# A change to a kernel

A Trainium2 kernel in raw Bass. Each change is traced through the code before it is run; then its result is given, and at the end why.

## The inputs

From the reference program:

~~~python
kernel_name = 'mk_hybrid_d2_jaxref_r8_9fb59e'
~~~

The reference program's inputs, by name, type and shape:

~~~text
L0_attn_a_x: float32 [8, 512, 128]
L0_attn_a_Wq: float32 [128, 128]
L0_attn_a_bq: float32 [128]
L0_attn_a_Wk: float32 [128, 128]
L0_attn_a_bk: float32 [128]
L0_attn_a_Wv: float32 [128, 128]
L0_attn_a_bv: float32 [128]
L0_attn_b_Wq: float32 [128, 128]
L0_attn_b_bq: float32 [128]
L0_attn_b_Wk: float32 [128, 128]
L0_attn_b_bk: float32 [128]
L0_attn_b_Wv: float32 [128, 128]
L0_attn_b_bv: float32 [128]
L0_attn_b_Wo: float32 [128, 128]
L0_attn_b_bo: float32 [128]
L0_attn_b_rel_table: float32 [255, 8]
L0_ffn_fast_b: float32 [16, 16]
L0_ffn_w_fc: float32 [512, 128]
L0_ffn_w_proj: float32 [128, 512]
L0_ffn_u: float32 [512, 16]
L0_ffn_v: float32 [16, 128]
L0_ffn_gate: float32 []
L1_attn_a_Wq: float32 [64, 64]
L1_attn_a_Wk: float32 [64, 64]
L1_attn_a_Wv: float32 [64, 64]
L1_attn_a_Wo: float32 [128, 64]
L1_attn_a_bo: float32 [128]
L1_attn_b_w_in: float32 [384, 128]
L1_attn_b_b_in: float32 [384]
L1_attn_b_w_out: float32 [128, 128]
L1_attn_b_b_out: float32 [128]
L1_ffn_W_base: float32 [128, 128]
L1_ffn_b_base: float32 [128]
L1_ffn_W_enc: float32 [8, 128, 32]
L1_ffn_b_enc: float32 [8, 32]
L1_ffn_W_dec: float32 [8, 32, 128]
L1_ffn_b_dec: float32 [8, 128]
L1_ffn_W_down: float32 [8, 128, 64]
L1_ffn_b_down: float32 [8, 64]
L1_ffn_W_up: float32 [8, 64, 128]
L1_ffn_b_up: float32 [8, 128]
L1_ffn_connected_idx: int32 [8]
~~~

## The kernel

This version passes the check below. Parts that the changes do not touch are left out, as marked.

~~~python
from contextlib import ExitStack
import concourse.bass as bass
from concourse import mybir
ALU = mybir.AluOpType
ACT = mybir.ActivationFunctionType
AX = mybir.AxisListType
F32 = mybir.dt.float32
BF16 = mybir.dt.bfloat16
I32 = mybir.dt.int32
P = 128
B, T, E = 8, 512, 128
NT = T // P
H = 16
HG, HPG = 4, 4
HT = T // 2
QU = 4
NU = HG * 2 * QU
COLS = HPG * HT // QU
POS, FULL, WINDOW = 0, 1, 2
DHEAD = (8, 4, 8)
A_UNITS = (((0, 0, 1), (1, 1, 2)), ((2, 0, 3),), ((3, 0, 4),))
RING = 3
HID = 512
FT = HID // P
RANK = 16
NA, AH, AR = 8, 32, 64
MAXLEN = 128
NREL = 2 * MAXLEN - 1
IB = 64
TAPS = 4
DELTAS = (192, 128, 64, 0, -64, -128)
RTL = 512
RWC = DELTAS[0] + TAPS - 1 + P + MAXLEN
ROWS = 64
SLOTS_Q = (0, 1, 2, 0, 1, 0)
SLOTS_K = (0, 0, 0, 1, 1, 2)
VC = 16
PREP_AT = 0
NEG = -1e30
EPS = 1e-5
PACK = AR + E + 1
PREP_SECTIONS = (
# ... lines 43 to 45 left out
SECTIONS = (
# ... lines 47 to 53 left out
OFF = {}
WCOLS = 0
# ... lines 56 to 58 left out
PREP_COLS = 0
for _name, _cols in PREP_SECTIONS:
    OFF[_name] = (WCOLS + PREP_COLS, _cols)
    PREP_COLS += _cols
MISC = frozenset(("turnx", "a_v", "a_q", "a_k", "a_out", "proj_v", "proj_q", "proj_k", "spread", "weigh", "renorm", "unturn",
                  "outproj", "hidden", "ffn_out", "enc", "dec", "total", "down", "up"))
LAGS = {"norm_a": 1, "norm_b": 1, "norm_c": 1, "newton": 0.5, "normalise": 0.5, "turnx": 3, "rest": 0, "ffn_out": 4, "down": 3}
DVE_LINKS = {"norm_a": NT, "norm_b": NT, "norm_c": 4, "newton": 3, "rest": 1, "a_out": 1, "renorm": 1, "bias": 1, "pick": 1, "select": 1}
POOL_LINKS = {"rest": 1}
class Event:
    def __init__(self, kind, args, counts):
        self.kind, self.args, self.c = kind, args, counts
def banks_of(u):
    return 2 if u[0] == "mha" and u[1] != WINDOW else 1
class Section:
    def __init__(self, base, trips=1):
        self.base, self.trips, self.c, self.events, self.marks = dict(base), trips, {}, [], {}
        self.filled = []
    def add(self, kind, *args):
        c = self.c
        if kind == "shift":
            c["banks"] = c.get("banks", 0) + banks_of(args)
        for k, n in ((kind, 1), ("misc", int(kind in MISC)), ("dve", DVE_LINKS.get(kind, 0)),
                     ("pool", POOL_LINKS.get(kind, 0))):
            if n:
                c[k] = c.get(k, 0) + n
        self.events.append(Event(kind, args, dict(c)))
    def after(self):
        return {k: self.base.get(k, 0) + self.trips * self.c.get(k, 0) for k in set(self.base) | set(self.c)}
def norm_events(x):
    return [("norm_a", x), ("norm_b",), ("norm_c",)] + [("newton", i) for i in range(3)] + [("normalise", x)]
def head_events(b):
    ffn = [*norm_events("xa"), ("turnx", "xnT")]
    ffn += [("hidden", t) for t in range(FT)] + [("ffn_out", "xa")]
    norm = [*norm_events("xa"), ("turnx", "xnT0")]
    first = [("load", b), *norm_events("xin"), ("turnx", "xnT"),
             ("a_v",), ("a_q",), ("a_k",)]
    return first, ffn + norm + proj_events(POS) + [("repeat", 0), ("spread", 0, 0), ("spread", 0, 1)]
def proj_events(a):
    return [("proj_q", a), ("proj_k", a), ("rest", a), ("proj_v", a), ("middle", a), ("low", a)]
def out_events(a, src, dst):
    return [("bias", a, src, dst), ("unturn", a), ("outproj", a, dst)]
def routed_events(x):
    ev = [*norm_events(x), ("turnx", "xnT")]
    ev += [("enc", 0), ("enc", 1)] + [("dec", n) for n in range(NA)] + [("total",)]
    ev += [("pick", n) for n in range(1, 9)] + [("select", n) for n in range(NA - 1)] + [("selected",), ("down",), ("up", x)]
    return ev
def mid1_events():
    ev = out_events(POS, "xa", "xb") + [*norm_events("xb"), ("turnx", "xnT")]
    ev += [("hidden", t) for t in range(FT)] + [("ffn_out", "xb")]
    return ev + [*norm_events("xb"), ("turnx", "xnT")] + proj_events(FULL)
def mid2_events():
    ev = out_events(FULL, "xb", "xc") + routed_events("xc")
    return ev + [*norm_events("xc"), ("turnx", "xnT")] + proj_events(WINDOW)
def tail_events(b):
    return out_events(WINDOW, "xc", "xout"), routed_events("xout") + [("store", b)]
def lag(e):
    if e == ("norm_a", "xin"):
        return 6
    return LAGS.get(e[0], 3 if e[0] in MISC else 0.3)
def pipeline(sec, units, light):
    steps = len(units) + 4 if units else 0
    due = {}
    for lo, hi, events in light:
        total, at, slot, ready = sum(lag(e) for e in events[1:]), 0, 0, 0
        for m, e in enumerate(events):
            at += lag(e) if m else 0
            slot = max(slot, int(3 * lo + 3 * (hi - lo) * at / max(total, 1)))
            if e[0] in ("turnx", "down"):
                slot = max(slot, ready + 4)
            if e[0] not in MISC:
                slot += (2 - slot) % 3
                ready = slot
            due.setdefault(slot, []).append(e)
    last = max([steps - 1] + [k // 3 for k in due])
    marks = sec.marks
    for k in range(last + 1):
        if k < len(units):
            u = units[k]
            need = 0
            if u[0] == "a":
                need = marks["a_k"]
            elif u[1] == POS and u[2] % QU == 0:
# ... lines 142 to 154 left out
        heavy = []
# ... lines 156 to 164 left out
            u = units[k][2]
            nxt = u // QU + 1
            if nxt < 2 * HG and u % QU in (0, 1):
                heavy.append(("spread", nxt, u % QU))
                if u % QU == 1 and nxt % 2 == 1 and nxt + 1 < 2 * HG:
                    heavy.append(("repeat", nxt // 2 + 1))
        for e in due.get(3 * k + 1, []):
            add_light(sec, e)
        if 0 <= k - 1 < len(units):
            sec.add("turn", *units[k - 1])
        for e in heavy + due.get(3 * k + 2, []):
            add_light(sec, e)
def add_light(sec, e):
    if e[0] == "norm_a":
        e = e + (sec.marks.get("x", 0),)
    if e[0] == "a_out":
        e = e + (sec.marks[("a", next(i for i, segs in enumerate(A_UNITS) for s in segs if s[0] == e[1]))],)
    if e[0] == "store":
        e = e + (sec.marks["x"],)
    if e[0] in ("rest", "pick"):
        e = e + (sec.marks["proj_k" if e[0] == "rest" else "total"],)
    sec.add(*e)
    if e[0] in ("a_out", "outproj", "ffn_out", "up"):
        sec.marks["x"] = sec.c["misc"]
    if e[0] in ("a_k", "proj_k", "total"):
        sec.marks[e[0]] = sec.c["misc"]
    if e[0] == "spread":
        sec.marks["spread", e[1]] = sec.c["misc"]
# ... lines 193 to 224 left out
    first, rest = head_events(0)
# ... lines 226 to 243 left out
def build(nc: bass.Bass, x: bass.AP, packed: bass.AP, cidx: bass.AP, out: bass.AP):
    relpad = nc.dram_tensor("relpad_scratch", (8, RTL), F32, kind="Internal").ap()
    sections = plan()
    with ExitStack() as ctx:
        def sb(name, shape, dt=F32):
            return ctx.enter_context(nc.sbuf_tensor(name, shape, dt))
        def sem(name):
            return ctx.enter_context(nc.semaphore(name))
        W = sb("W", [P, WCOLS])
        PT = sb("PT", [P, 2, NT * HPG * HT])
        PREP = PT[:, :, :].rearrange("p u n -> p (u n)")[:, 0:PREP_COLS]
        TERN = PT[:, :, :].rearrange("p u n -> p (u n)")[:, PREP_COLS:PREP_COLS + 5 * HID].rearrange(
            "p (n i) -> p n i", n=5)
        relrow = PT[:, :, :].rearrange("p u n -> p (u n)")[0:8, PREP_COLS + 5 * HID:PREP_COLS + 5 * HID + RTL]
        def w(name, rows=P):
            o, n = OFF[name]
            return W[0:rows, o:o + n] if o < WCOLS else PREP[0:rows, o - WCOLS:o - WCOLS + n]
        ident_b = sb("ident_b", [P, P], BF16)
        negident_b = sb("negident_b", [P, P], BF16)
        ones_b = sb("ones_b", [P, P], BF16)
        ones_f = sb("ones_f", [P, P])
        masks = sb("masks", [P, 2, P], BF16)
        zero_col = sb("zero_col", [P, 1])
        cidx_i = sb("cidx_i", [P, NA], I32)
        cidx_f = sb("cidx_f", [P, NA])
        wrap = sb("wrap", [P, NA])
        Wfc = sb("Wfc", [P, HID])
        Wpr = sb("Wpr", [P, FT, E])
        relwin = sb("relwin", [P, RWC])
        relparts = sb("relparts", [8, 3, 2], BF16)
# ... lines 274 to 276 left out
        X = {n: sb(n, [P, NT, E]) for n in ("xin", "xa", "xb", "xc", "xout")}
        stats = sb("stats", [P, NT, 6])
        mv = sb("mv", [P, NT, 2])
        fence = sb("fence", [P, 1])
        var = sb("var", [P, NT])
        nhvar = sb("nhvar", [P, NT])
        rs = [sb(f"rs{i}", [P, NT]) for i in range(2)]
        nt = [sb(f"nt{i}", [P, NT]) for i in range(2)]
        xn = sb("xn", [P, NT, E])
        xnT = {"xnT": sb("xnT", [E, T]), "xnT0": sb("xnT0", [E, T])}
        QF = sb("QF", [P, T])
        KF = sb("KF", [P, T])
        Q3 = sb("Q3", [P, 3, T], BF16)
        K3 = sb("K3", [P, 3, T], BF16)
        VA = sb("VA", [P, NT, E + 2])
        QOs = [sb(f"QO{i}", [P, H, T], BF16) for i in range(2)]
        KOs = [sb(f"KO{i}", [P, H, T], BF16) for i in range(2)]
        VO = [sb(f"VO{a}", [P, NT, H, VC]) for a in range(3)]
        WR = sb("WR", [P, HPG, 16, 8])
        QH = sb("QH", [P, 2, HPG, HT])
        MX = sb("MX", [P, RING, COLS], BF16)
        NM = sb("NM", [P, RING, 2])
        DG = sb("DG", [P, RING, 2, P], BF16)
        OS = sb("OS", [P, T])
        rec = sb("rec", [P, NT, HPG])
        AN = [sb(f"AN{a}", [P, NT, E]) for a in range(3)]
        ATT = sb("ATT", [E, T])
        Qrest, Krest = ATT, xn[:, :, :].rearrange("p t e -> p (t e)")
        arec = sb("arec", [P, 1])
        HB = sb("HB", [P, FT, T])
        EH, DF = HB[:, 0:2, :], HB[:, 2:4, :]
        PTA = HB[:, 0:len(A_UNITS), :]
        sq = sb("sq", [P, T], BF16)
        MID = sb("MID", [P, T])
        SEL = sb("SEL", [P, 2, PACK])
        LP = sb("LP", [P, NA])
        ch = sb("ch", [P, 8, NA])
        SB = ctx.enter_context(nc.psum_tensor("SB", [P, RING, 1024], F32))
        TB = ctx.enter_context(nc.psum_tensor("TB", [P, 1024], BF16))
        MB = ctx.enter_context(nc.psum_tensor("MB", [P, 512], F32))
# ... lines 317 to 327 left out
        pool_step = sem("pool_step")
        misc_filled = sem("misc_filled")
        misc_read = sem("misc_read")
        scores_ready = sem("scores_ready")
        colmax_ready = sem("colmax_ready")
        colmax_turned = sem("colmax_turned")
        rowmax_ready = sem("rowmax_ready")
        shift_ready = sem("shift_ready")
        scores_shifted = sem("scores_shifted")
        probs_ready = sem("probs_ready")
        normed = sem("normed")
        q_parts = sem("q_parts")
        k_parts = sem("k_parts")
        operands_in = sem("operands_in")
        wq_repeated = sem("wq_repeated")
        squared = sem("squared")
        loss_part = sem("loss_part")
        adapter_ready = sem("adapter_ready")
        class Walk:
            def __init__(self, sec, trip):
                self.sec, self.trip = sec, trip
            def n(self, ev, kind, back=0, times=1, before=0):
                return self.upto(ev.c.get(kind, 0) - back, kind, times, before)
            def upto(self, local, kind, times=1, before=0):
                v = (self.sec.base.get(kind, 0) + local) * times + before
                if self.trip is None:
                    return v
                assert v > 0, kind
                return self.trip * (self.sec.c[kind] * times) + v
            def ring(self, ev, kind, size):
                assert self.trip is None or self.sec.c[kind] % size == 0, (kind, self.sec.c[kind])
                return (self.sec.base.get(kind, 0) + ev.c[kind] - 1) % size
            def batch(self, b):
                return b if self.trip is None else self.trip + b
        def walk(eng, handlers):
            for sec in sections:
                if sec.trips == 1:
                    go = Walk(sec, None)
                    for ev in sec.events:
                        if ev.kind in handlers:
                            handlers[ev.kind](go, ev, *ev.args)
                else:
                    with eng.Fori(0, sec.trips) as trip:
                        go = Walk(sec, trip)
                        for ev in sec.events:
                            if ev.kind in handlers:
                                handlers[ev.kind](go, ev, *ev.args)
        def wait(eng, semaphore, value):
            if not isinstance(value, int) or value > 0:
                eng.wait_ge(semaphore, value)
# ... lines 378 to 389 left out
        def slot(r, nh=1):
            return SB[:, r, :].rearrange("p (t h i) -> p t h i", t=NT, h=nh)
        def pt(half):
            return PT[:, half % 2, :].rearrange("p (t h i) -> p t h i", t=NT, h=HPG)
        def operand(a, tensors):
            r0 = ROWS if a == FULL else 0
            return tensors[1 if a == WINDOW else 0], r0
        block = ctx.enter_context(nc.Block())
        @block.sync
        def _(sp):
            cuts = [0, OFF["onehot"][0], OFF["enc"][0], WCOLS]
            sp.dma_start(cidx_i[:, :], cidx).then_inc(w_loaded, 16)
            sp.dma_start(PREP, packed[:, WCOLS:]).then_inc(w_loaded, 16)
            for n in range(3):
                sp.dma_start(W[:, cuts[n]:cuts[n + 1]], packed[:, cuts[n]:cuts[n + 1]]).then_inc(w_loaded, 16)
            sp.wait_ge(prep_pool, 1)
            sp.dma_start(relpad, relrow).then_inc(stored, 16)
            sp.wait_ge(stored, 16)
            for a in range(16):
                y0 = 15 * TAPS - TAPS * a
                sp.dma_start(relwin[8 * a:8 * a + 8, :], relpad[:, y0:y0 + RWC]).then_inc(rel_loaded, 16)
            sp.wait_ge(prep_pool, 2)
            for s, part in enumerate(SLOTS_K):
                sp.dma_start(relclip_c[8 * s:8 * s + 8, :], relparts[:, part, :]).then_inc(clip_loaded, 16)
            def rows_of(ap):
                return ap.rearrange("o (t p) e -> p (o t) e", p=P)
            def load(go, ev, b):
                wait(sp, misc_read, go.n(ev, "misc"))
                src = x[b:b + 1] if go.trip is None else x[bass.ds(go.batch(b), 1), :, :]
                sp.dma_start(X["xin"][:, :, :], rows_of(src)).then_inc(x_loaded, 16)
            def place(a, part, slots, tensors, src):
                dst, r0 = operand(a, tensors)
                d = DHEAD[a]
                for s in range(6):
                    if slots[s] == part:
                        r = r0 + d * s
                        sp.dma_start(dst[r:r + d, :, :], src[0:d * H, part, :]).then_inc(operands_in, 16)
            def proj_q(go, ev, a):
                wait(sp, misc_read, go.n(ev, "misc"))
                place(a, 0, SLOTS_Q, QOs, Q3)
            def proj_k(go, ev, a):
                wait(sp, misc_read, go.n(ev, "misc"))
                place(a, 0, SLOTS_K, KOs, K3)
            def middle(go, ev, a):
                wait(sp, q_parts, go.n(ev, "middle", times=2, before=-1))
                place(a, 1, SLOTS_Q, QOs, Q3)
                wait(sp, k_parts, go.n(ev, "middle", times=2, before=-1))
                place(a, 1, SLOTS_K, KOs, K3)
            def low(go, ev, a):
                wait(sp, q_parts, go.n(ev, "low", times=2))
                place(a, 2, SLOTS_Q, QOs, Q3)
                wait(sp, k_parts, go.n(ev, "low", times=2))
                place(a, 2, SLOTS_K, KOs, K3)
            def store(go, ev, b, mark):
                wait(sp, misc_read, go.upto(mark, "misc"))
                dst = out[b:b + 1] if go.trip is None else out[bass.ds(go.batch(b), 1), :, :]
                sp.dma_start(rows_of(dst), X["xout"][:, :, :]).then_inc(stored, 16)
            walk(sp, {"load": load, "proj_q": proj_q, "proj_k": proj_k, "middle": middle, "low": low, "store": store})
            sp.wait_ge(stored, 16 * B + 16)
        @block.gpsimd
        def _(pool):
            pool.memset(ones_b[:, :], 1.0)
            pool.memset(ones_f[:, :], 1.0)
            pool.memset(zero_col[:, :], 0.0)
            for t in QOs + KOs:
                pool.memset(t[:, :, :], 0.0)
            for v in VO:
                pool.memset(v[:, :, :, :], 0.0)
            pool.memset(VA[:, :, :], 1.0)
            pool.memset(MID[:, :], 1.0)
            pool.memset(AN[FULL][:, :, :], 0.0)
            pool.memset(relclip_c[:, :], 0.0).then_inc(prep_pool_step, 1)
            pool.wait_ge(prep_pool_step, 1)
            for v in VO:
                pool.memset(v[:, :, :, 8:9], 1.0)
            pool.wait_ge(w_loaded, 16 * 5)
            rel = w("relT", 8)
            pool.tensor_copy(relrow[:, 0:MAXLEN], rel[:, 0:1].broadcast_to([8, MAXLEN]))
            pool.tensor_copy(relrow[:, MAXLEN:MAXLEN + NREL], rel)
            pool.tensor_copy(relrow[:, MAXLEN + NREL:RTL], rel[:, NREL - 1:NREL].broadcast_to([8, RTL - MAXLEN - NREL])
                             ).then_inc(prep_pool, 1)
            ends = rel[:, 0:NREL:NREL - 1]
            pool.tensor_copy(relparts[:, 0, :], ends).then_inc(prep_pool_step, 1)
            pool.wait_ge(prep_pool_step, 2)
            pool.tensor_tensor(relrest[:, :], ends, relparts[:, 0, :], ALU.subtract).then_inc(prep_pool_step, 1)
            pool.wait_ge(prep_pool_step, 3)
            pool.tensor_copy(relparts[:, 1, :], relrest[:, :]).then_inc(prep_pool_step, 1)
            pool.wait_ge(prep_pool_step, 4)
            pool.tensor_tensor(relparts[:, 2, :], relrest[:, :], relparts[:, 1, :], ALU.subtract
                               ).then_inc(prep_pool, 1)
            pool.wait_ge(clip_loaded, 16 * 6)
            pool.tensor_copy(relclip[:, :, :], relclip_c[:, :].unsqueeze(2).broadcast_to([ROWS, 2, P])
                             ).then_inc(prep_pool, 1)
            def rest(go, ev, a, mark):
                k = slice(0, DHEAD[a] * H)
                pool.wait_ge(misc_read, go.upto(mark, "misc"))
                pool.tensor_tensor(Krest[k, :], KF[k, :], K3[k, 0, :], ALU.subtract).then_inc(pool_step, 1)
            def middle(go, ev, a):
                k = slice(0, DHEAD[a] * H)
                pool.tensor_tensor(K3[k, 1, :], KF[k, :], K3[k, 0, :], ALU.subtract).then_inc(k_parts, 1)
            def low(go, ev, a):
                k = slice(0, DHEAD[a] * H)
                pool.wait_ge(pool_step, go.n(ev, "pool"))
                pool.wait_ge(k_parts, go.n(ev, "low", times=2, before=-1))
                pool.tensor_tensor(K3[k, 2, :], Krest[k, :], K3[k, 1, :], ALU.subtract).then_inc(k_parts, 1)
            def repeat(go, ev, hg):
                pool.wait_ge(misc_filled, go.n(ev, "misc"))
                pool.tensor_tensor(
                    WR[:, :, :, :],
                    w("wqn0")[:, 32 * hg:32 * hg + 32].rearrange("p (h d) -> p h d", h=HPG).unsqueeze(2)
                    .broadcast_to([P, HPG, 16, 8]),
                    ones_f[:, :].rearrange("p (a d) -> p a d", a=16).unsqueeze(1).broadcast_to([P, HPG, 16, 8]),
                    ALU.mult).then_inc(wq_repeated, 1)
            def hidden(go, ev, t):
                pool.wait_ge(misc_read, go.n(ev, "misc"))
                pool.tensor_tensor(HB[:, t, :], HB[:, t, :], HB[:, t, :], ALU.mult).then_inc(squared, 1)
            walk(pool, {"rest": rest, "middle": middle, "low": low, "repeat": repeat, "hidden": hidden})
        @block.tensor
        def _(pe):
            idf = w("ident")
            pe.wait_ge(prep_dve, 1)
            for t in range(FT):
                ins = pe.transpose(SB[:, 0, P * t:P * t + P], TERN[:, 0, P * t:P * t + P], idf)
# ... lines 513 to 524 left out
            def take(go, ev):
                wait(pe, misc_read, go.n(ev, "misc", back=1))
            def scores(go, ev, what, *args):
                r = go.ring(ev, "scores", RING)
# ... lines 529 to 579 left out
            def turn(go, ev, what, *args):
                r = go.ring(ev, "turn", RING)
                pe.wait_ge(colmax_ready, go.n(ev, "turn"))
                wait(pe, rowmax_ready, go.n(ev, "turn", back=1))
                for q in range(len(A_UNITS[args[0]]) if what == "a" else 2):
                    ins = pe.transpose(TB[:, P * q:P * q + P], MX[:, r, P * q:P * q + P], ident_b[:, :])
                ins.then_inc(colmax_turned, 1)
# ... lines 587 to 602 left out
            def a_v(go, ev):
                take(go, ev)
                for t in range(NT):
                    ins = pe.matmul(MB[:, P * t:P * t + P], xnT["xnT"][:, P * t:P * t + P], w("wv_a"), start=True, stop=True)
                ins.then_inc(misc_filled, 1)
            def a_q(go, ev):
                take(go, ev)
                pe.matmul(MB[:, :], w("wq_a"), xnT["xnT"][:, :], start=True, stop=True).then_inc(misc_filled, 1)
            def a_k(go, ev):
                take(go, ev)
                pe.matmul(MB[:, :], w("wk_a"), xnT["xnT"][:, :], start=True, stop=True).then_inc(misc_filled, 1)
            def a_out(go, ev, it, mark):
                take(go, ev)
                pe.wait_ge(probs_ready, go.upto(mark, "banks"))
                ui, c0, n = next((i, s[1], s[2]) for i, segs in enumerate(A_UNITS) for s in segs if s[0] == it)
                for j in range(n):
                    ins = pe.matmul(MB[:, 0:E + 2], PTA[:, ui, P * (c0 + j):P * (c0 + j) + P], VA[:, j, :],
                                    start=(j == 0), stop=(j == n - 1))
                ins.then_inc(misc_filled, 1)
            def source(a):
                return (xnT["xnT0"] if a == POS else xnT["xnT"]), (E if a != FULL else E // 2)
            def proj_q(go, ev, a):
                take(go, ev)
                src, ein = source(a)
                pe.matmul(MB[:, :], w(f"wq{a}", ein), src[0:ein, :], start=True, stop=True).then_inc(misc_filled, 1)
            def proj_k(go, ev, a):
                take(go, ev)
                src, ein = source(a)
                pe.matmul(MB[:, :], w(f"wk{a}", ein), src[0:ein, :], start=True, stop=True).then_inc(misc_filled, 1)
# ... lines 632 to 639 left out
            def spread(go, ev, half, pair):
                take(go, ev)
                pe.wait_ge(wq_repeated, go.n(ev, "repeat"))
                for n in range(2):
                    ins = pe.matmul(MB[:, HT * n:HT * n + HT], WR[:, 2 * pair + n, :, :].rearrange("p a d -> p (a d)"),
                                    xnT["xnT0"][:, HT * (half % 2):HT * (half % 2) + HT], start=True, stop=True)
                ins.then_inc(misc_filled, 1)
            def weigh(go, ev, a, half, mark):
# ... lines 648 to 659 left out
                ins.then_inc(misc_filled, 1)
            def renorm(go, ev, a, hg):
                take(go, ev)
                for t in range(NT):
                    ins = pe.transpose(MB[:, P * t:P * t + P], OS[:, P * t:P * t + P], idf)
                ins.then_inc(misc_filled, 1)
            def unturn(go, ev, a):
                take(go, ev)
                for t in range(NT):
                    ins = pe.transpose(MB[:, P * t:P * t + P], AN[a][:, t, :], idf)
                ins.then_inc(misc_filled, 1)
            def outproj(go, ev, a, dst):
                take(go, ev)
                for t in range(NT):
                    ins = pe.matmul(MB[:, E * t:E * t + E], ATT[:, P * t:P * t + P], w(f"wo{a}"), start=True, stop=True)
                ins.then_inc(misc_filled, 1)
            def turnx(go, ev, dst):
                take(go, ev)
                pe.wait_ge(normed, go.n(ev, "normalise"))
                for t in range(NT):
                    ins = pe.transpose(MB[:, P * t:P * t + P], xn[:, t, :], idf)
                ins.then_inc(misc_filled, 1)
            def hidden(go, ev, t):
                take(go, ev)
                pe.matmul(MB[:, :], Wfc[:, P * t:P * t + P], xnT["xnT"][:, :], start=True, stop=True
                          ).then_inc(misc_filled, 1)
            def ffn_out(go, ev, dst, *_):
                take(go, ev)
                pe.wait_ge(squared, go.n(ev, "hidden"))
                for t in range(NT):
                    for c in range(FT):
                        ins = pe.matmul(MB[:, E * t:E * t + E], HB[:, c, P * t:P * t + P], Wpr[:, c, :],
                                        start=(c == 0), stop=(c == FT - 1))
                ins.then_inc(misc_filled, 1)
            def enc(go, ev, c):
                take(go, ev)
                pe.matmul(MB[:, :], w("enc")[:, P * c:P * c + P], xnT["xnT"][:, :], start=True, stop=True
                          ).then_inc(misc_filled, 1)
            def dec(go, ev, n):
                take(go, ev)
                pe.matmul(MB[:, :], w("dec")[:, E * n:E * n + E], EH[:, n // 4, :], start=True, stop=True
                          ).then_inc(misc_filled, 1)
            def total(go, ev):
                take(go, ev)
                pe.wait_ge(loss_part, go.n(ev, "dec"))
                pe.matmul(MB[:, 0:NA], ones_f[:, :], LP[:, :], start=True, stop=True).then_inc(misc_filled, 1)
            def down(go, ev):
                take(go, ev)
                pe.wait_ge(adapter_ready, go.n(ev, "selected"))
                pe.matmul(MB[0:AR, :], SEL[:, (NA - 1) % 2, 0:AR], xnT["xnT"][:, :], start=True, stop=True
                          ).then_inc(misc_filled, 1)
            def up(go, ev, dst, *_):
                take(go, ev)
                for t in range(NT):
                    pe.matmul(MB[:, E * t:E * t + E], xnT["xnT"][:, P * t:P * t + P], w("w_base"), start=True, stop=False)
                    ins = pe.matmul(MB[:, E * t:E * t + E], MID[:, P * t:P * t + P], SEL[:, (NA - 1) % 2, AR:AR + E],
                                    start=False, stop=True)
                ins.then_inc(misc_filled, 1)
# ... lines 718 to 722 left out
        def _(act):
            act.wait_ge(w_loaded, 16 * 5)
            act.wait_ge(prep_pool, 3)
            def shift(go, ev, what, *args):
                r = go.ring(ev, "shift", RING)
                if what == "a":
                    act.wait_ge(scores_shifted, go.n(ev, "banks"))
                    cols = P * sum(n for _, _, n in A_UNITS[args[0]])
                    act.activation(PTA[:, args[0], 0:cols], SB[:, r, 0:cols], ACT.Exp, scale=float(E) ** -0.5
                                   ).then_inc(probs_ready, 1)
                    return
                a, u = args
                h0, nh, i0, ni, tiles = unit(a, u)
                lo, hi = min(tiles), max(tiles) + 1
                il, hl = i0 % HT, h0 % HPG
                banks = banks_of((what, a, u))
                parts = [(lo, hi)] if a != FULL else [(0, 2), (2, 4)]
                for n, (lo, hi) in enumerate(parts):
                    act.wait_ge(scores_shifted, go.n(ev, "banks", back=len(parts) - 1 - n))
                    act.activation(pt(u // QU)[:, lo:hi, hl:hl + nh, il:il + ni], slot(r, nh)[:, lo:hi, :, :], ACT.Exp,
                                   scale=8.0 ** -0.5).then_inc(probs_ready, banks // len(parts))
            def copy_out(go, ev, dst, src, func=ACT.Copy, **kw):
                act.wait_ge(misc_filled, go.n(ev, "misc"))
                act.activation(dst, src, func, **kw).then_inc(misc_read, 1)
            def a_q(go, ev):
                copy_out(go, ev, QF[:, :], MB[:, :], ACT.Identity, bias=w("bq_a"))
            def a_k(go, ev):
                copy_out(go, ev, KF[:, :], MB[:, :], ACT.Identity, bias=w("bk_a"))
            def both(go, ev, full, high, a, bias):
                rows = DHEAD[a] * H
                bias = w(bias) if a != FULL else zero_col[0:rows, :]
                act.wait_ge(misc_filled, go.n(ev, "misc"))
                act.activation(full[0:rows, :], MB[0:rows, :], ACT.Identity, bias=bias)
                act.activation(high[0:rows, 0, :], MB[0:rows, :], ACT.Identity, bias=bias).then_inc(misc_read, 1)
            def proj_q(go, ev, a):
                both(go, ev, QF, Q3, a, f"bq{a}")
            def proj_k(go, ev, a):
                both(go, ev, KF, K3, a, f"bk{a}")
            def weigh(go, ev, a, half, mark):
                copy_out(go, ev, OS[:, HT * (half % 2):HT * (half % 2) + HT], MB[:, 0:HT])
            def unturn(go, ev, a):
                copy_out(go, ev, ATT[:, :], MB[:, :])
            def turnx(go, ev, dst):
                copy_out(go, ev, xnT[dst][:, :], MB[:, :])
            def hidden(go, ev, t):
                copy_out(go, ev, HB[:, t, :], MB[:, :], ACT.Relu)
            def enc(go, ev, c):
                copy_out(go, ev, EH[:, c, :], MB[:, :], ACT.Relu, bias=w("b_enc")[:, c:c + 1])
            def dec(go, ev, n):
                act.wait_ge(misc_read, go.n(ev, "misc"))
                wait(act, loss_part, go.n(ev, "dec", back=1))
                act.activation(sq[:, :], DF[:, n % 2, :], ACT.Square, accum_out=LP[:, n:n + 1]).then_inc(loss_part, 1)
            def down(go, ev):
                copy_out(go, ev, MID[0:AR, :], MB[0:AR, :], ACT.Relu, bias=SEL[0:AR, (NA - 1) % 2, PACK - 1:PACK])
            walk(act, {"shift": shift, "a_q": a_q, "a_k": a_k, "proj_q": proj_q, "proj_k": proj_k, "weigh": weigh,
                       "unturn": unturn, "turnx": turnx, "hidden": hidden, "enc": enc, "dec": dec, "down": down})
        @block.vector
        def _(dve):
            dve.wait_ge(w_loaded, 16 * 5)
            steps = [0]
            def done(ins):
                steps[0] += 1
                ins.then_inc(prep_step, 1)
            def plink(ins):
                done(ins)
                dve.wait_ge(prep_step, steps[0])
# ... lines 789 to 829 left out
            def step(ins):
                ins.then_inc(dve_step, 1)
            def settle(go, ev, back=0):
                wait(dve, dve_step, go.n(ev, "dve", back=back))
            def filled(go, ev):
                dve.wait_ge(misc_filled, go.n(ev, "misc"))
# ... lines 836 to 850 left out
            def turn(go, ev, what, *args):
# ... lines 852 to 859 left out
                ins.then_inc(shift_ready, 1)
            def norm_a(go, ev, src, mark):
                if src == "xin":
                    dve.wait_ge(x_loaded, go.n(ev, "load", times=16))
                else:
                    dve.wait_ge(misc_read, go.upto(mark, "misc"))
                for t in range(NT):
                    step(dve.bn_stats(stats[:, t, :], X[src][:, t, :]))
            def norm_b(go, ev):
                settle(go, ev, NT)
                dve.tensor_copy(fence[:, :], w("ident")[:, 0:1])
                for t in range(NT):
                    step(dve.bn_aggr(mv[:, t, :], stats[:, t, :]))
            def norm_c(go, ev):
                settle(go, ev, 4)
                step(dve.tensor_scalar(nhvar[:, :], mv[:, :, 1], EPS, -0.5, ALU.add, ALU.mult))
                step(dve.tensor_scalar(var[:, :], mv[:, :, 1], EPS, None, ALU.add))
                settle(go, ev, 2)
                step(dve.tensor_scalar(rs[0][:, :].bitcast(I32), var[:, :].bitcast(I32), 1, None, ALU.logical_shift_right))
                settle(go, ev, 1)
                step(dve.tensor_scalar(rs[1][:, :].bitcast(I32), rs[0][:, :].bitcast(I32), -1.0, float(0x5F3759DF),
                                       ALU.mult, ALU.add))
            def newton(go, ev, it):
                old, new = rs[(it + 1) % 2], rs[it % 2]
                settle(go, ev, 3)
                step(dve.tensor_tensor(nt[0][:, :], old[:, :], old[:, :], ALU.mult))
                settle(go, ev, 2)
                step(dve.tensor_tensor(nt[1][:, :], nt[0][:, :], nhvar[:, :], ALU.mult))
                settle(go, ev, 1)
                step(dve.scalar_tensor_tensor(out=new[:, :], in0=nt[1][:, :], scalar=1.5, in1=old[:, :],
                                              op0=ALU.add, op1=ALU.mult))
            def normalise(go, ev, src):
                settle(go, ev)
                wait(dve, k_parts, go.n(ev, "low", times=2))
                for t in range(NT):
                    ins = dve.tensor_scalar(xn[:, t, :], X[src][:, t, :], mv[:, t, 0:1], rs[0][:, t:t + 1],
                                            ALU.subtract, ALU.mult)
                ins.then_inc(normed, 1)
            def rest(go, ev, a, mark):
                q = slice(0, DHEAD[a] * H)
                dve.wait_ge(misc_read, go.upto(mark, "misc"))
                step(dve.tensor_tensor(Qrest[q, :], QF[q, :], Q3[q, 0, :], ALU.subtract))
            def middle(go, ev, a):
                q = slice(0, DHEAD[a] * H)
                dve.tensor_tensor(Q3[q, 1, :], QF[q, :], Q3[q, 0, :], ALU.subtract).then_inc(q_parts, 1)
            def low(go, ev, a):
                q = slice(0, DHEAD[a] * H)
                settle(go, ev)
                dve.wait_ge(q_parts, go.n(ev, "low", times=2, before=-1))
                dve.tensor_tensor(Q3[q, 2, :], Qrest[q, :], Q3[q, 1, :], ALU.subtract).then_inc(q_parts, 1)
            def a_v(go, ev):
                filled(go, ev)
                dve.tensor_tensor(VA[:, :, 0:E], MB[:, :].rearrange("p (t e) -> p t e", t=NT),
                                  w("bv_a").unsqueeze(1).broadcast_to([P, NT, E]), ALU.add).then_inc(misc_read, 1)
            def a_out(go, ev, it, mark):
                filled(go, ev)
                step(dve.reciprocal(arec[:, :], MB[:, E:E + 1]))
                settle(go, ev)
                dve.scalar_tensor_tensor(out=X["xa"][:, it, :], in0=MB[:, 0:E], scalar=arec[:, :],
                                         in1=X["xin"][:, it, :], op0=ALU.mult, op1=ALU.add).then_inc(misc_read, 1)
# ... lines 920 to 939 left out
            def renorm(go, ev, a, hg):
                filled(go, ev)
                d = DHEAD[a]
                src = MB[:, :].rearrange("p (t h c) -> p t h c", t=NT, h=HPG)
                step(dve.reciprocal(rec[:, :, :], src[:, :, :, 8]))
                settle(go, ev)
                dve.tensor_tensor(AN[a][:, :, HPG * d * hg:HPG * d * (hg + 1)].rearrange("p t (h d) -> p t h d", h=HPG),
                                  src[:, :, :, 0:d], rec[:, :, :].unsqueeze(3).broadcast_to([P, NT, HPG, d]), ALU.mult
                                  ).then_inc(misc_read, 1)
            def bias(go, ev, a, src, dst):
                if dst == "xout":
                    wait(dve, stored, go.n(ev, "store", times=16, before=16))
                step(dve.tensor_tensor(X[dst][:, :, :], X[src][:, :, :], w(f"bo{a}").unsqueeze(1).broadcast_to([P, NT, E]),
                                       ALU.add))
            def add(go, ev, dst):
                filled(go, ev)
                dve.tensor_tensor(X[dst][:, :, :], X[dst][:, :, :], MB[:, :].rearrange("p (t e) -> p t e", t=NT), ALU.add
                                  ).then_inc(misc_read, 1)
            def outproj(go, ev, a, dst):
                settle(go, ev)
                add(go, ev, dst)
            def ffn_out(go, ev, dst):
                add(go, ev, dst)
            def dec(go, ev, n):
                filled(go, ev)
                wait(dve, loss_part, go.n(ev, "dec", back=2))
                dve.scalar_tensor_tensor(out=DF[:, n % 2, :], in0=MB[:, :], scalar=w("b_dec")[:, n:n + 1],
                                         in1=xnT["xnT"][:, :], op0=ALU.add, op1=ALU.subtract).then_inc(misc_read, 1)
            loss, least, later, first_, hot, picked, cid, hot2 = (ch[:, i, :] for i in range(8))
            def total(go, ev):
                filled(go, ev)
                dve.tensor_copy(loss, MB[:, 0:NA]).then_inc(misc_read, 1)
            def pick(go, ev, n, mark):
                if n == 1:
                    dve.wait_ge(misc_read, go.upto(mark, "misc"))
                    step(dve.tensor_reduce(least[:, 0:1], loss, AX.X, ALU.min))
                    return
# ... lines 977 to 991 left out
            packs = w("pack").rearrange("p (n c) -> p n c", n=NA)
            def select(go, ev, n):
                settle(go, ev, 1)
                if n == 0:
                    step(dve.tensor_scalar(SEL[:, 0, :], packs[:, 0, :], hot2[:, 0:1], None, ALU.mult))
                else:
                    step(dve.scalar_tensor_tensor(out=SEL[:, n % 2, :], in0=packs[:, n, :], scalar=hot2[:, n:n + 1],
                                                  in1=SEL[:, (n - 1) % 2, :], op0=ALU.mult, op1=ALU.add))
            def selected(go, ev):
                settle(go, ev)
                n = NA - 1
                dve.scalar_tensor_tensor(out=SEL[:, n % 2, :], in0=packs[:, n, :], scalar=hot2[:, n:n + 1],
                                         in1=SEL[:, (n - 1) % 2, :], op0=ALU.mult, op1=ALU.add).then_inc(adapter_ready, 1)
            def up(go, ev, dst):
                add(go, ev, dst)
            walk(dve, {"scores": scores, "turn": turn, "norm_a": norm_a, "norm_b": norm_b, "norm_c": norm_c,
                       "newton": newton, "normalise": normalise, "rest": rest, "middle": middle, "low": low, "a_v": a_v,
                       "a_out": a_out, "proj_v": proj_v, "spread": spread, "renorm": renorm, "bias": bias,
                       "outproj": outproj, "ffn_out": ffn_out, "dec": dec, "total": total, "pick": pick,
                       "select": select, "selected": selected, "up": up})
def layout(i):
    import numpy as np
    f = np.float32
    s = {}
    r = np.arange(P)
    s["ident"] = np.eye(P, dtype=f)
    s["keep1"] = np.where(r[:, None] <= r[None, :], 0, NEG).astype(f)
    s["keep0"] = np.where(r[:, None] >= r[None, :], 0, NEG).astype(f)
    s["onehot"] = ((np.arange(IB)[None, :] // TAPS) % 16 == r[:, None] // 8).astype(f)
    s["iota"] = np.broadcast_to(np.arange(NA, dtype=f), (P, NA))
    rep = lambda v: np.broadcast_to(v, (P,) + v.shape[-1:])
    s["gate"] = rep(i["L0_ffn_gate"].reshape(1, 1))
    s["w_fc"] = i["L0_ffn_w_fc"].reshape(FT, P, E).transpose(1, 0, 2).reshape(P, FT * E)
    s["w_proj"] = i["L0_ffn_w_proj"]
    s["fast_b"], s["uT"], s["v"] = i["L0_ffn_fast_b"], i["L0_ffn_u"].T, i["L0_ffn_v"]
    for n in "qk":
        s[f"w{n}_a"] = i[f"L0_attn_a_W{n}"].T
        s[f"b{n}_a"] = i[f"L0_attn_a_b{n}"][:, None]
    s["wv_a"], s["bv_a"] = i["L0_attn_a_Wv"].T, rep(i["L0_attn_a_bv"])
    s["relT"] = i["L0_attn_b_rel_table"][::-1].T
    w_in, b_in = i["L1_attn_b_w_in"], i["L1_attn_b_b_in"]
    heads = (
        [i[f"L0_attn_b_W{n}"] for n in "qkv"] + [i[f"L0_attn_b_b{n}"] for n in "qkv"] + [i["L0_attn_b_Wo"], i["L0_attn_b_bo"]],
        [i[f"L1_attn_a_W{n}"] for n in "qkv"] + [None] * 3 + [i["L1_attn_a_Wo"], i["L1_attn_a_bo"]],
        [w_in[E * n:E * n + E] for n in range(3)] + [b_in[E * n:E * n + E] for n in range(3)]
        + [i["L1_attn_b_w_out"], i["L1_attn_b_b_out"]],
    )
    for a, (wq, wk, wv, bq, bk, bv, wo, bo) in enumerate(heads):
        d = DHEAD[a]
        for n, m in (("q", wq), ("k", wk)):
            s[f"w{n}{a}"] = np.zeros((P, E), f)
            s[f"w{n}{a}"][0:m.shape[1], 0:d * H] = m.reshape(H, d, -1).transpose(2, 1, 0).reshape(-1, d * H)
        s[f"wv{a}"] = wv.T
        if bq is not None:
            for n, m in (("q", bq), ("k", bk)):
                s[f"b{n}{a}"] = m.reshape(H, d).T.reshape(-1, 1)
            s[f"bv{a}"] = rep(bv)
        s[f"wo{a}"], s[f"bo{a}"] = wo.T, rep(bo)
    s["wqn0"] = heads[0][0].T
    s["bqr0"] = np.tile(heads[0][3].reshape(H, 8).T, (16, 1))
    s["enc"] = i["L1_ffn_W_enc"].transpose(1, 0, 2).reshape(E, NA * AH)
    s["b_enc"] = i["L1_ffn_b_enc"].reshape(2, P).T
    dec = np.zeros((P, NA, E), f)
    for n in range(NA):
        dec[AH * (n % 4):AH * (n % 4) + AH, n] = i["L1_ffn_W_dec"][n]
    s["dec"], s["b_dec"] = dec.reshape(P, NA * E), i["L1_ffn_b_dec"].T
    pack = np.zeros((P, NA, PACK), f)
    pack[:, :, 0:AR] = i["L1_ffn_W_down"].transpose(1, 0, 2)
    pack[0:AR, :, AR:AR + E] = i["L1_ffn_W_up"].transpose(1, 0, 2)
    pack[AR, :, AR:AR + E] = i["L1_ffn_b_up"]
    pack[AR + 1, :, AR:AR + E] = i["L1_ffn_b_base"]
    pack[0:AR, :, PACK - 1] = i["L1_ffn_b_down"].T
    s["pack"] = pack.reshape(P, NA * PACK)
    s["w_base"] = i["L1_ffn_W_base"]
    packed = np.zeros((P, WCOLS + PREP_COLS), f)
    for name, cols in SECTIONS + PREP_SECTIONS:
        v = s[name]
        assert v.shape[1] == cols, (name, v.shape)
        packed[0:v.shape[0], OFF[name][0]:OFF[name][0] + cols] = v
    return packed
def kernel(**inputs):
# ... lines 1073 to 1082 left out
    args = [nc.dram_tensor(n, a.shape, mybir.dt.from_np(a.dtype), kind="ExternalInput").ap() for n, a in arrays.items()]
    args.append(nc.dram_tensor("out_dram", (B, T, E), F32, kind="ExternalOutput").ap())
# ... lines 1085 to 1088 left out
~~~

## The check

Each version is built for the chip and then run in the instruction-level simulator with its race detector on. The run must end, and the outputs must be finite and agree with the reference within bounds. A version can fail by a data race, a semaphore race, a deadlock, NaN or inf, wrong values, a read of memory that it has not written, or a refusal by the build. The simulator fills memory that was never written with NaN and refuses most reads of bytes that still belong to an earlier tile.

## Change 1, to the kernel above

~~~diff
--- before.py
+++ after.py
@@ -62,9 +62,9 @@
     PREP_COLS += _cols
 MISC = frozenset(("turnx", "a_v", "a_q", "a_k", "a_out", "proj_v", "proj_q", "proj_k", "spread", "weigh", "renorm", "unturn",
                   "outproj", "hidden", "ffn_out", "enc", "dec", "total", "down", "up"))
-LAGS = {"norm_a": 1, "norm_b": 1, "norm_c": 1, "newton": 0.5, "normalise": 0.5, "turnx": 3, "rest": 0, "ffn_out": 4, "down": 3}
-DVE_LINKS = {"norm_a": NT, "norm_b": NT, "norm_c": 4, "newton": 3, "rest": 1, "a_out": 1, "renorm": 1, "bias": 1, "pick": 1, "select": 1}
-POOL_LINKS = {"rest": 1}
+LAGS = {"norm_a": 1, "norm_b": 1, "norm_c": 1, "norm_d": 0.5, "turnx": 5, "rest": 0, "ffn_out": 4, "down": 3}
+DVE_LINKS = {"norm_a": NT, "norm_b": NT, "norm_c": 3, "rest": 1, "a_out": 1, "renorm": 1, "bias": 1, "pick": 1, "select": 1}
+POOL_LINKS = {"norm_d": 13, "rest": 1}
 class Event:
     def __init__(self, kind, args, counts):
         self.kind, self.args, self.c = kind, args, counts
@@ -86,7 +86,7 @@
     def after(self):
         return {k: self.base.get(k, 0) + self.trips * self.c.get(k, 0) for k in set(self.base) | set(self.c)}
 def norm_events(x):
-    return [("norm_a", x), ("norm_b",), ("norm_c",)] + [("newton", i) for i in range(3)] + [("normalise", x)]
+    return [("norm_a", x), ("norm_b",), ("norm_c",), ("norm_d", x)]
 def head_events(b):
     ffn = [*norm_events("xa"), ("turnx", "xnT")]
     ffn += [("hidden", t) for t in range(FT)] + [("ffn_out", "xa")]
@@ -125,14 +125,14 @@
             at += lag(e) if m else 0
             slot = max(slot, int(3 * lo + 3 * (hi - lo) * at / max(total, 1)))
             if e[0] in ("turnx", "down"):
-                slot = max(slot, ready + 4)
+                slot = max(slot, ready + 5)
             if e[0] not in MISC:
                 slot += (2 - slot) % 3
                 ready = slot
             due.setdefault(slot, []).append(e)
     last = max([steps - 1] + [k // 3 for k in due])
     marks = sec.marks
-    for k in range(last + 1):
+    for k in range(last + 2):
         if k < len(units):
             u = units[k]
             need = 0
@@ -168,6 +168,8 @@
                 heavy.append(("spread", nxt, u % QU))
                 if u % QU == 1 and nxt % 2 == 1 and nxt + 1 < 2 * HG:
                     heavy.append(("repeat", nxt // 2 + 1))
+        if heavy:
+            due[3 * k + 3] = due.pop(3 * k + 1, []) + due.pop(3 * k + 2, []) + due.get(3 * k + 3, [])
         for e in due.get(3 * k + 1, []):
             add_light(sec, e)
         if 0 <= k - 1 < len(units):
@@ -264,6 +266,7 @@
         ones_f = sb("ones_f", [P, P])
         masks = sb("masks", [P, 2, P], BF16)
         zero_col = sb("zero_col", [P, 1])
+        three_halves = sb("three_halves", [P, NT])
         cidx_i = sb("cidx_i", [P, NA], I32)
         cidx_f = sb("cidx_f", [P, NA])
         wrap = sb("wrap", [P, NA])
@@ -281,7 +284,7 @@
         var = sb("var", [P, NT])
         nhvar = sb("nhvar", [P, NT])
         rs = [sb(f"rs{i}", [P, NT]) for i in range(2)]
-        nt = [sb(f"nt{i}", [P, NT]) for i in range(2)]
+        nt = [sb(f"nt{i}", [P, NT]) for i in range(3)]
         xn = sb("xn", [P, NT, E])
         xnT = {"xnT": sb("xnT", [E, T]), "xnT0": sb("xnT0", [E, T])}
         QF = sb("QF", [P, T])
@@ -336,11 +339,13 @@
         scores_shifted = sem("scores_shifted")
         probs_ready = sem("probs_ready")
         normed = sem("normed")
+        seeded = sem("seeded")
         q_parts = sem("q_parts")
         k_parts = sem("k_parts")
         operands_in = sem("operands_in")
         wq_repeated = sem("wq_repeated")
         squared = sem("squared")
+        error_ready = sem("error_ready")
         loss_part = sem("loss_part")
         adapter_ready = sem("adapter_ready")
         class Walk:
@@ -451,6 +456,7 @@
             pool.memset(ones_b[:, :], 1.0)
             pool.memset(ones_f[:, :], 1.0)
             pool.memset(zero_col[:, :], 0.0)
+            pool.memset(three_halves[:, :], 1.5)
             for t in QOs + KOs:
                 pool.memset(t[:, :, :], 0.0)
             for v in VO:
@@ -480,6 +486,22 @@
             pool.wait_ge(clip_loaded, 16 * 6)
             pool.tensor_copy(relclip[:, :, :], relclip_c[:, :].unsqueeze(2).broadcast_to([ROWS, 2, P])
                              ).then_inc(prep_pool, 1)
+            def link(go, ev, k, ins):
+                ins.then_inc(pool_step, 1)
+                pool.wait_ge(pool_step, go.n(ev, "pool", back=POOL_LINKS[ev.kind] - k))
+            def norm_d(go, ev, src):
+                pool.wait_ge(seeded, go.n(ev, "norm_c"))
+                pool.tensor_tensor(xn[:, :, :], X[src][:, :, :], mv[:, :, 0:1].broadcast_to([P, NT, E]), ALU.subtract
+                                   ).then_inc(pool_step, 1)
+                k = 1
+                for it in range(3):
+                    old, new = rs[(it + 1) % 2], rs[it % 2]
+                    for dst, in0, in1, op in ((nt[0], old, old, ALU.mult), (nt[1], nt[0], nhvar, ALU.mult),
+                                              (nt[2], nt[1], three_halves, ALU.add), (new, nt[2], old, ALU.mult)):
+                        k += 1
+                        link(go, ev, k, pool.tensor_tensor(dst[:, :], in0[:, :], in1[:, :], op))
+                pool.tensor_tensor(xn[:, :, :], xn[:, :, :], rs[0][:, :].unsqueeze(2).broadcast_to([P, NT, E]), ALU.mult
+                                   ).then_inc(normed, 1)
             def rest(go, ev, a, mark):
                 k = slice(0, DHEAD[a] * H)
                 pool.wait_ge(misc_read, go.upto(mark, "misc"))
@@ -503,7 +525,11 @@
             def hidden(go, ev, t):
                 pool.wait_ge(misc_read, go.n(ev, "misc"))
                 pool.tensor_tensor(HB[:, t, :], HB[:, t, :], HB[:, t, :], ALU.mult).then_inc(squared, 1)
-            walk(pool, {"rest": rest, "middle": middle, "low": low, "repeat": repeat, "hidden": hidden})
+            def dec(go, ev, n):
+                pool.wait_ge(misc_read, go.n(ev, "misc"))
+                pool.tensor_tensor(DF[:, n % 2, :], DF[:, n % 2, :], xnT["xnT"][:, :], ALU.subtract
+                                   ).then_inc(error_ready, 1)
+            walk(pool, {"norm_d": norm_d, "dec": dec, "rest": rest, "middle": middle, "low": low, "repeat": repeat, "hidden": hidden})
         @block.tensor
         def _(pe):
             idf = w("ident")
@@ -675,7 +701,7 @@
                 ins.then_inc(misc_filled, 1)
             def turnx(go, ev, dst):
                 take(go, ev)
-                pe.wait_ge(normed, go.n(ev, "normalise"))
+                pe.wait_ge(normed, go.n(ev, "norm_d"))
                 for t in range(NT):
                     ins = pe.transpose(MB[:, P * t:P * t + P], xn[:, t, :], idf)
                 ins.then_inc(misc_filled, 1)
@@ -768,10 +794,17 @@
                 copy_out(go, ev, HB[:, t, :], MB[:, :], ACT.Relu)
             def enc(go, ev, c):
                 copy_out(go, ev, EH[:, c, :], MB[:, :], ACT.Relu, bias=w("b_enc")[:, c:c + 1])
+            def square(go, ev, back, n):
+                act.wait_ge(error_ready, go.n(ev, "dec", back=back))
+                wait(act, loss_part, go.n(ev, "dec", back=back + 1))
+                act.activation(sq[:, :], DF[:, n % 2, :], ACT.Square, accum_out=LP[:, n:n + 1]).then_inc(loss_part, 1)
             def dec(go, ev, n):
-                act.wait_ge(misc_read, go.n(ev, "misc"))
-                wait(act, loss_part, go.n(ev, "dec", back=1))
-                act.activation(sq[:, :], DF[:, n % 2, :], ACT.Square, accum_out=LP[:, n:n + 1]).then_inc(loss_part, 1)
+                wait(act, loss_part, go.n(ev, "dec", back=2))
+                copy_out(go, ev, DF[:, n % 2, :], MB[:, :], ACT.Identity, bias=w("b_dec")[:, n:n + 1])
+                if n > 0:
+                    square(go, ev, 1, n - 1)
+                if n == NA - 1:
+                    square(go, ev, 0, n)
             def down(go, ev):
                 copy_out(go, ev, MID[0:AR, :], MB[0:AR, :], ACT.Relu, bias=SEL[0:AR, (NA - 1) % 2, PACK - 1:PACK])
             walk(act, {"shift": shift, "a_q": a_q, "a_k": a_k, "proj_q": proj_q, "proj_k": proj_k, "weigh": weigh,
@@ -871,30 +904,14 @@
                 for t in range(NT):
                     step(dve.bn_aggr(mv[:, t, :], stats[:, t, :]))
             def norm_c(go, ev):
-                settle(go, ev, 4)
+                settle(go, ev, 3)
                 step(dve.tensor_scalar(nhvar[:, :], mv[:, :, 1], EPS, -0.5, ALU.add, ALU.mult))
                 step(dve.tensor_scalar(var[:, :], mv[:, :, 1], EPS, None, ALU.add))
-                settle(go, ev, 2)
+                settle(go, ev, 1)
                 step(dve.tensor_scalar(rs[0][:, :].bitcast(I32), var[:, :].bitcast(I32), 1, None, ALU.logical_shift_right))
-                settle(go, ev, 1)
-                step(dve.tensor_scalar(rs[1][:, :].bitcast(I32), rs[0][:, :].bitcast(I32), -1.0, float(0x5F3759DF),
-                                       ALU.mult, ALU.add))
-            def newton(go, ev, it):
-                old, new = rs[(it + 1) % 2], rs[it % 2]
-                settle(go, ev, 3)
-                step(dve.tensor_tensor(nt[0][:, :], old[:, :], old[:, :], ALU.mult))
-                settle(go, ev, 2)
-                step(dve.tensor_tensor(nt[1][:, :], nt[0][:, :], nhvar[:, :], ALU.mult))
-                settle(go, ev, 1)
-                step(dve.scalar_tensor_tensor(out=new[:, :], in0=nt[1][:, :], scalar=1.5, in1=old[:, :],
-                                              op0=ALU.add, op1=ALU.mult))
-            def normalise(go, ev, src):
                 settle(go, ev)
-                wait(dve, k_parts, go.n(ev, "low", times=2))
-                for t in range(NT):
-                    ins = dve.tensor_scalar(xn[:, t, :], X[src][:, t, :], mv[:, t, 0:1], rs[0][:, t:t + 1],
-                                            ALU.subtract, ALU.mult)
-                ins.then_inc(normed, 1)
+                dve.tensor_scalar(rs[1][:, :].bitcast(I32), rs[0][:, :].bitcast(I32), -1.0, float(0x5F3759DF),
+                                  ALU.mult, ALU.add).then_inc(seeded, 1)
             def rest(go, ev, a, mark):
                 q = slice(0, DHEAD[a] * H)
                 dve.wait_ge(misc_read, go.upto(mark, "misc"))
@@ -960,11 +977,6 @@
                 add(go, ev, dst)
             def ffn_out(go, ev, dst):
                 add(go, ev, dst)
-            def dec(go, ev, n):
-                filled(go, ev)
-                wait(dve, loss_part, go.n(ev, "dec", back=2))
-                dve.scalar_tensor_tensor(out=DF[:, n % 2, :], in0=MB[:, :], scalar=w("b_dec")[:, n:n + 1],
-                                         in1=xnT["xnT"][:, :], op0=ALU.add, op1=ALU.subtract).then_inc(misc_read, 1)
             loss, least, later, first_, hot, picked, cid, hot2 = (ch[:, i, :] for i in range(8))
             def total(go, ev):
                 filled(go, ev)
@@ -1005,9 +1017,9 @@
             def up(go, ev, dst):
                 add(go, ev, dst)
             walk(dve, {"scores": scores, "turn": turn, "norm_a": norm_a, "norm_b": norm_b, "norm_c": norm_c,
-                       "newton": newton, "normalise": normalise, "rest": rest, "middle": middle, "low": low, "a_v": a_v,
+                       "rest": rest, "middle": middle, "low": low, "a_v": a_v,
                        "a_out": a_out, "proj_v": proj_v, "spread": spread, "renorm": renorm, "bias": bias,
-                       "outproj": outproj, "ffn_out": ffn_out, "dec": dec, "total": total, "pick": pick,
+                       "outproj": outproj, "ffn_out": ffn_out, "total": total, "pick": pick,
                        "select": select, "selected": selected, "up": up})
 def layout(i):
     import numpy as np
~~~

### Trace

1. Hunks, in order.
   - `LAGS`, `DVE_LINKS`, `POOL_LINKS`: `norm_c` goes from 4 to 3 links, `norm_d` gets 13 on `pool_step`, `turnx` lag is 5.
   - `norm_events`: three `newton` and `normalise` become one `norm_d`.
   - `pipeline`: `ready + 5`, one more trip, and events deferred to `3 * k + 3` when `heavy` is non-empty.
   - New `three_halves`, third `nt`, semaphores `seeded` and `error_ready`, memset of 1.5.
   - Pool gains `link`, `norm_d`, `dec`; PE `turnx` counts `norm_d`.
   - ACT `dec` copies MB to DF and squares one event late.
   - DVE `norm_c` ends in `seeded`; DVE `newton`, `normalise`, `dec` go, with their waits on `dve_step`, `k_parts`, `misc_filled`, `loss_part`.

2. Does the DVE link count match? `norm_c` begins with `settle(go, ev, 3)`, the total before its own steps, so all `bn_aggr` results are in. nhvar is step 1, var step 2; `settle(go, ev, 1)` asks for base+2. The shift is step 3 and `settle(go, ev)` asks for base+3. The final write of rs[1] increments `seeded` and not `dve_step`, so the constant 3 is exact. nhvar, mv and rs[0] are complete before `seeded` rises.

3. Does the Pool link count match? With B the total before the event, `n(ev, "pool")` is B+13. The first subtract increments to B+1. The first linked multiply has k=2 and waits for B+13-11 = B+2, which needs both increments. The middle link k=7 waits for B+7. The last link k=13 waits for B+13. 1+12 = 13 increments. The final multiply reads xn and rs[0] after all of them. A following `rest` adds one, and `low` waits for the accumulated total.

4. Is the arithmetic the same? it=0 takes rs[1] to rs[0], it=1 rs[0] to rs[1], it=2 rs[1] to rs[0]. Each trip forms (old*old*nhvar + 1.5)*old, with nhvar = -0.5(var+eps). The result is (x - mean)*rs[0]. The operands are [P, 4] or broadcast [P, 4, 128], all fp32 in SBUF, so Pool touches no PSUM. three_halves is written before the Pool wait on `prep_pool_step`; each nt entry is written before it is read.

5. Pool now reads X[src], mv, nhvar and rs, and DVE overwrites mv, nhvar and rs at the next norm. Can DVE run ahead? `normed` rises after the last read, PE `turnx` waits on it, then `misc_filled`, then ACT's `misc_read`. The next `norm_a` on xa, xb or xc waits for the mark of an output later than that `turnx`. For xin, `load` waits `misc_read` to its own position and `norm_a` waits `x_loaded`. This closes if the earlier `turnx` is emitted before the `load`; that placement belongs to `plan`, which is left out. xin is reloaded only after the later misc events.

6. Krest is xn. The removed `wait(dve, k_parts, ...)` kept the DVE write behind Pool's `low` read. Is the new write open to the same race? `low` and `norm_d` are both on Pool and in that order. The Trainium skill (GPSIMD Engine Reference) says a core starts instruction N+1 when it has finished its share of N, and warns only about partitions that a different core wrote. Both instructions use partition p for partition p, so each core meets its own bytes in order. The wait also ordered KF reads before the next ACT write. `rest` increments `pool_step`, which `low` waits on; `middle` increments `k_parts`, which `low` also waits on. Both reads are complete before `low`, hence before `normed`.

7. Routed loss, n=0. ACT waits `loss_part` by back=2 (nothing in the first pass), copies MB plus bias to DF[0] and raises `misc_read`. Pool `dec` waits that same misc count, which also covers `turnx`'s xnT, and raises `error_ready` to 1. n=1: ACT copies to DF[1], then `square(go, ev, 1, 0)` waits `error_ready` 1 and `loss_part` 0. n=2: `loss_part` must reach 1, so DF[0] is free. n=7: the copy needs 6, then square 6 needs `error_ready` 7 and `loss_part` 6, square 7 needs 8 and 7. `loss_part` reaches 8, which PE `total` asks for.

8. Second routed pass, n=0: count 9, so `loss_part` 7 suffices; only square 7 may be open and it reads DF[1]. n=1 asks for 8. Inside a `Fori` the smallest argument is base plus 1 minus 2, the same form as the removed DVE wait, so the `v > 0` assertion meets no smaller number. Square at n=1 uses back 2 on count 2, i.e. base+0, which is larger.

9. Who still relied on DVE's `dec`? MB is now read by ACT before PE's `take` is satisfied. EH and DF share HB: ACT's first DF write follows a later `misc_filled` than `ffn_out`'s reads. Later ACT writes to HB or xnT follow square 7, which waited for Pool's last xnT and DF accesses. LP is rewritten at n=1, long after `total` was filled and read.

10. Can ACT and Pool wait in a circle? ACT at dec n needs Pool dec n-1, which needs the `misc_read` of dec n-1, already incremented by ACT. At n=7 the copy comes before the square that waits on Pool. `norm_d` waits on DVE's earlier `norm_c`. Every printed wait names the same or an earlier event, apart from none found.

11. Does deferral reorder events? The new list is slot 3k+1, then 3k+2, then 3k+3, so list order stays. An event deferred from k=last lands in slot 3(last+1), which `last + 2` now visits. Heavy spreads are not moved, so their marks keep their step. The consumption of slot 3k is in the left-out lines of `pipeline`; nothing printed drops it.

12. Space and names: 32 bytes of new data per partition before padding, two semaphores. Removed handlers are gone from the walk dictionaries; no printed consumer counts `normalise` or `newton`.

13. No fault is met on the printed lines. The riskiest new access is `norm_d` writing xn over Krest without `k_parts`, closed by Pool's per-core order with equal partitions. Next is DVE's rewriting of mv and rs, closed by `normed` and the misc chain. The residual risk lies in the event placement by `plan` and `pipeline`, where the larger lags could make lists overlap. The forecast is a pass.

Verdict before the run: it passes the check (chance of passing: 77 in 100).

### Result

The version failed with a data race.

~~~text
RaceCondition: Single-core race (core 0)
WRITE(xn) without proper synchronization with prior op READ(xn) which is Pool instruction #373, but this WRITE is only synchronized with Pool instructions through #372.
Prior Instruction I-1257 :  PL TensorTensor wait:S[k_parts]>=R[Pool_tmp_1254] out=[dt.bfloat16@K3_set+1024:[[1536, 64], [1, 512]]] in=[dt.float32@xn_set:[[512, 64], [1, 512]], dt.bfloat16@K3_set+512:[[1536, 64], [1, 512]]] op=AluOpType.subtract  update:S[k_parts]++1
Current Instruction I-1261 :  PL TensorTensor wait:S[seeded]>=R[Pool_tmp_1258] out=[dt.float32@xn_set:[[512, 128], [1, 512]]] in=[dt.float32@xout_set:[[512, 128], [1, 512]], dt.float32@mv_set:[[8, 128], [2, 4], [0, 128]]] op=AluOpType.subtract  update:S[pool_step]++1
~~~

## Trying a fix

Step 6 of the trace looked at this pair and wrongly cleared it. The message names xn: the prior operation, I-1257, is Pool instruction #373, the subtract in `low` that reads Krest, a view of xn, and raises `k_parts`. The current one, I-1261, is the first subtract of `norm_d` on xout. It waits only for `seeded` and is ordered only behind Pool through #372. The change removed `wait(dve, k_parts, go.n(ev, "low", times=2))` with `normalise` and gave `norm_d` nothing in its place; queue order on Pool is not completion. A repair has to make the first write of xn wait for the last `low`. `middle` and `low` each add one to `k_parts`, so twice the count of `low` is the value. A wait before the final multiply would be too late. No other printed place shows the same slip.

~~~diff
--- before.py
+++ after.py
@@ -492,4 +492,5 @@
             def norm_d(go, ev, src):
                 pool.wait_ge(seeded, go.n(ev, "norm_c"))
+                wait(pool, k_parts, go.n(ev, "low", times=2))
                 pool.tensor_tensor(xn[:, :, :], X[src][:, :, :], mv[:, :, 0:1].broadcast_to([P, NT, E]), ALU.subtract
                                    ).then_inc(pool_step, 1)
~~~

The new wait stands between `low`'s increment and the first write of xn, so I-1257 is complete before I-1261 starts. Its count is the one that `normalise` used, and the helper skips zero before any `low`. Both increments belong to earlier instructions, one on Pool itself, so no circle arises. The later multiply is covered through `link`. What remains is a second race that this one hid, likely in the order set by the left-out `plan` lines. Chance of passing: 84 in 100.

The patched version passed the check.

The run confirms that this one line ends the report and that no other fault shows (not run on a chip). It cures the fault that the check reports: it orders the subtract behind the read and gives up only their overlap. The same wait in DVE's `norm_c`, ahead of the write that raises `seeded`, would serve only if no `low` is placed between a `norm_c` and its `norm_d`, since the count is taken at the event. That placement rests on the lists in `plan`, which is left out. The forecast's "one on Pool itself" is wrong: Pool's `middle` and `low` both raise `k_parts`, so both increments are Pool's.

## Why change 1 failed

The rule comes from the check's message: Pool's program order does not count as completion of a prior read. Before the change, DVE's wait in `normalise` held the write of `xn` behind it.

On a chip likely no harm (not run): both operands start at partition 0, so each core meets its own partitions, and the Trainium skill (GPSIMD Engine Reference) says a core starts the next instruction after finishing its share.

The trace in hindsight. Step 6 went wrong with "Both instructions use partition p for partition p, so each core meets its own bytes in order." That is an argument about the chip's cores. It was assumed, unchecked, that the race detector gives the same credit, and step 13 rested the pass on it again.

The printed code pointed the other way. Pool's `low` waits `k_parts` for Pool's own `middle`, and `pool_step` for Pool's own `rest`, on equal partitions. The preparation code waits `prep_pool_step` between dependent Pool instructions, and the new `link` waits after each of its twelve operations, as step 3 had counted. The first write of `xn` had no such wait for the Pool read before it.

The recounts of steps 2, 3, 7 and 8 hold: 3 links, 13 links, and `loss_part` 7 for the ninth `dec`. Step 10's phrase "apart from none found" says nothing and should read that no circular wait was found.

To carry over. When a write moves to the engine that still reads the old bytes, and its semaphore wait is deleted on the way, check that a wait still covers that read's completion. For Pool under this race detector, program order with equal partitions does not replace it.
